# A change to a kernel

A Trainium2 kernel in raw Bass. Each change is traced through the code before it is run; then its result is given, and at the end why.

## The inputs

From the reference program:

~~~python
kernel_name = 'mk_macaron_d1_jaxref_r8_0dc3fc'
~~~

The reference program's inputs, by name, type and shape:

~~~text
L0_attn_hidden_states: float32 [16, 256, 128]
L0_attn_Wq: float32 [128, 128]
L0_attn_Wk: float32 [128, 128]
L0_attn_Wv: float32 [128, 128]
L0_attn_Wo: float32 [128, 128]
L0_ffn_gate_w: float32 [8, 128]
L0_ffn_expert_bias: float32 [8]
L0_ffn_w1: float32 [8, 128, 352]
L0_ffn_w2: float32 [8, 352, 128]
L0_ffn_w3: float32 [8, 128, 352]
~~~

## The kernel

This version passes the check below. Parts that the changes do not touch are left out, as marked.

~~~python
from contextlib import ExitStack
import concourse.bass as bass
import numpy as np
from concourse import mybir
P = 128
BATCH, SEQ, D = 16, 256, 128
HEADS, HD = 16, 8
PAIRS = HEADS // 2
EXPERTS, HIDDEN, TOP_K = 8, 352, 2
TILES = BATCH * SEQ // P
HALVES = 2
TH = TILES // HALVES
NB = BATCH // HALVES
NT = TOP_K * TH + EXPERTS - 1
NP = TOP_K * TH // 2
NS = EXPERTS - 1
NL = NP + NS
HC = -(-HIDDEN // P)
HT = HIDDEN - (HC - 1) * P
WROW = 2 * HIDDEN + HC * D
WRING = 4
LN_EPS = 1e-5
FAR = 1e30
# ... lines 24 to 29 stand in the diff
F32, BF16, I32 = mybir.dt.float32, mybir.dt.bfloat16, mybir.dt.int32
ALU, ACT, AX = mybir.AluOpType, mybir.ActivationFunctionType, mybir.AxisListType
C_ID, C_BEFORE, C_ONES = 0, P, 2 * P
C_REV = 3 * P
# ... lines 34 to 40 stand in the diff
    c[:, C_BEFORE:C_BEFORE + P] = np.triu(np.ones((P, P)), 1)
    c[:, C_ONES:C_ONES + P] = 1
    c[:, C_REV:C_STEP] = EXPERTS - np.arange(EXPERTS)
# ... lines 44 to 54 stand in the diff
def build(nc, x, wq, wk, wv, wo, gate, bias, experts, consts, out):
    with ExitStack() as ctx:
        def sb(name, shape, dt=F32):
            return ctx.enter_context(nc.sbuf_tensor(name, shape, dt))
        def sem(name):
            return ctx.enter_context(nc.semaphore(name))
        X = sb("X", [P, TILES, D])
        CT = sb("CT", [P, C_END])
        WR = sb("WR", [P, WRING, WROW])
        GATE = sb("GATE", [P, EXPERTS])
        BIAS = sb("BIAS", [P, EXPERTS])
        ident = CT[:, C_ID:C_ID + P]
        ones = CT[:, C_ONES:C_ONES + P]
        stats6 = sb("stats6", [P, TH, 6])
        mean, var, rstd, rough = ([sb(f"{n}{h}", [P, TH]) for h in range(HALVES)]
                                  for n in ("mean", "var", "rstd", "rough"))
# ... lines 71 to 77 stand in the diff
        shifted, weight, score = sb("shifted", te3), sb("weight", te3), sb("score", te3)
        biased, found = sb("biased", te3), sb("found", te3)
        chosen = sb("chosen", [P, TOP_K, TH, EXPERTS])
        picked = sb("picked", [P, TOP_K, TH, EXPERTS])
        colmax, total = sb("colmax", [P, TH]), sb("total", [P, TH])
        coef = sb("coef", [P, TOP_K, TH])
        et3 = [P, EXPERTS, TH]
        taken, upto, place = sb("taken", et3), sb("upto", et3), sb("place", et3)
# ... lines 86 to 88 left out
        start, limit, beyond, wrapped = (sb(n, [P, EXPERTS]) for n in ("start", "limit", "beyond", "wrapped"))
        over = sb("over", [P, EXPERTS, TH])
        passed = sb("passed", [P, NL, EXPERTS])
        slot_f = sb("slot_f", [P, TOP_K, TH])
# ... lines 93 to 106 stand in the diff
        xa, xaT = sb("xa", [P, 2, D]), sb("xaT", [P, SEQ])
        split = sb("split", [P, 2, 3, SEQ], BF16)
        resid = sb("resid", [P, 2, SEQ])
        QS = [sb(f"QS{q}", [P, PAIRS, SEQ], BF16) for q in range(3)]
        KS = [sb(f"KS{q}", [P, PAIRS, SEQ], BF16) for q in range(3)]
        V1 = [sb(f"V1_{q}", [P, 2, HEADS, 32]) for q in range(4)]
# ... lines 113 to 117 left out
        rsum, on = sb("rsum", [P, 2, HEADS]), sb("on", [P, 2, D])
        onT = sb("onT", [P, SEQ])
        scratch = nc.dram_tensor("stacks", [2, 2, 2, PAIRS, HD, NTERM, SEQ], BF16).ap()
        banks = ctx.enter_context(nc.psum_tensor("banks", [P, 8, 512], F32))
        PS = [banks[:, b, :] for b in range(8)]
# ... lines 123 to 138 stand in the diff
        s_st = [sem(f"s_st{r}") for r in range(RING)]
        GC = 4
        s_gath = [[sem(f"s_gath{h}_{c}") for c in range(GC)] for h in range(HALVES)]
        s_comb = sem("s_comb")
        s_out = sem("s_out")
        s_xa, s_at, s_ate, s_qk, s_v, s_ve = (sem(n) for n in ("s_xa", "s_at", "s_ate", "s_qk", "s_v", "s_ve"))
        s_hi, s_res, s_mid, s_lo = (sem(n) for n in ("s_hi", "s_res", "s_mid", "s_lo"))
        s_wr = [sem(f"s_wr{q}") for q in range(2)]
        s_stack = [[sem(f"s_stack{q}_{c}") for c in range(2)] for q in range(3)]
        s_mrow = [sem(f"s_mrow{q}") for q in range(3)]
        s_s, s_max, s_nm, s_nmt, s_nmte = (sem(n) for n in ("s_s", "s_max", "s_nm", "s_nmt", "s_nmte"))
        s_sc, s_exp2, s_av, s_ove = (sem(n) for n in ("s_sc", "s_exp2", "s_av", "s_ove"))
        s_ot, s_on, s_ont, s_onte, s_proj, s_add = (sem(n) for n in ("s_ot", "s_on", "s_ont", "s_onte",
                                                                     "s_proj", "s_add"))
        s_wa, s_vzero = sem("s_wa"), sem("s_vzero")
        chain = [0]
        def link(eng, ins):
            chain[0] += 1
            ins.then_inc(s_dve, 1)
            eng.wait_ge(s_dve, chain[0])
        block = ctx.enter_context(nc.Block())
        def norm_stats(eng, h, tiles, mean):
            for t in range(0, TH, 4):
                for i in range(t, t + 4):
# ... lines 163 to 168 stand in the diff
            link(eng, eng.tensor_tensor(var[h][:], stats6[:, :, 2], stats6[:, :, 5], ALU.add))
            yield
            link(eng, eng.tensor_scalar(mean, msum[:], 0.5, None, ALU.mult))
            link(eng, eng.scalar_tensor_tensor(msq[:], mdiff[:], 0.25, mdiff[:], ALU.mult, ALU.mult))
            link(eng, eng.tensor_scalar(var[h][:], var[h][:], 1.0 / D, LN_EPS, ALU.mult, ALU.add))
            eng.tensor_tensor(var[h][:], var[h][:], msq[:], ALU.add).then_inc(s_var, 1)
            yield
        def norm_root(eng, n, h, rstd):
            yield
            eng.wait_ge(s_pow, n + 1)
            link(eng, eng.tensor_tensor(rr[:], rough[h][:], rough[h][:], ALU.mult))
# ... lines 180 to 188 stand in the diff
            yield from norm_root(eng, n, h, rstd[h][:])
# ... lines 190 to 198 stand in the diff
                if k:
                    eng.wait_ge(s_lg, RG * g + k)
                    eng.tensor_copy(logits[:, 4 * k - 4:4 * k, :],
                                    PS[7][:, 0:4 * EXPERTS].rearrange("p (t e) -> p t e", e=EXPERTS))\
                       .then_inc(s_lgread, 1)
                if k + 1 < RG:
                    normed(k + 1)
                for _ in range(6):
                    yield
            eng.wait_ge(s_lg, RG * (g + 1))
# ... lines 209 to 215 stand in the diff
            link(eng, eng.tensor_reduce(colmax[:], logits[:], AX.X, ALU.max))
            yield
            eng.tensor_tensor(shifted[:], logits[:], over_e(colmax[:, :]), ALU.subtract).then_inc(s_shift, 1)
# ... lines 219 to 242 left out
            eng.tensor_reduce(rowsum[:], taken[:], AX.X, ALU.add).then_inc(s_rowsum, 1)
            yield
            for k in range(TOP_K):
# ... lines 246 to 256 stand in the diff
            eng.wait_ge(s_count, g + 1)
            before, counts = PS[7][:, 0:EXPERTS], PS[7][:, EXPERTS:2 * EXPERTS]
            et = [P, EXPERTS, TH]
# ... lines 260 to 277 left out
            link(eng, eng.tensor_scalar(beyond[:], beyond[:], float(P), float(2 * NP * P), ALU.mult, ALU.add))
            link(eng, eng.scalar_tensor_tensor(beyond[:], last_pair[:], -2.0 * P, beyond[:], ALU.mult, ALU.add))
            yield
# ... lines 281 to 287 stand in the diff
            link(eng, eng.tensor_tensor(over[:], over[:], over_te(beyond), ALU.mult))
            yield
            link(eng, eng.tensor_tensor(place[:], place[:], over_te(start), ALU.add))
            link(eng, eng.tensor_tensor(place[:], place[:], over[:], ALU.add))
            yield
            for k in range(TOP_K):
                link(eng, eng.tensor_tensor(picked[:, k], chosen[:, k],
# ... lines 295 to 308 stand in the diff
                                            CT[:, C_TILE + first:C_TILE + last].unsqueeze(2).to_broadcast(ne),
                                            end[:, :].unsqueeze(1).to_broadcast(ne), ALU.is_ge))
            yield
            link(eng, eng.tensor_reduce(expert_f[:], passed[:], AX.X, ALU.add))
# ... lines 313 to 326 stand in the diff
                eng.wait_ge(s_rte, RG * g + k + 1)
                for i in range(4):
                    last = eng.matmul(PS[7][:, i * EXPERTS:(i + 1) * EXPERTS], xrT[:, i, :], GATE[:],
                                      start=True, stop=True)
                last.then_inc(s_lg, 1)
                for _ in range(4):
                    yield
            for _ in range(12):
                yield
            eng.wait_ge(s_rowsum, g + 1)
# ... lines 337 to 343 stand in the diff
            for k in range(RG):
# ... lines 345 to 350 stand in the diff
            eng.activation(weight[:], shifted[:], ACT.Exp).then_inc(s_exp, 1)
            yield
# ... lines 353 to 395 stand in the diff
                g, l, w, row = load_of(i)
                if l == 0:
                    eng.wait_ge(s_expert, g + 1)
                e = eng.value_load(expert[g % HALVES][0:1, l:l + 1], min_val=0, max_val=EXPERTS - 1)
# ... lines 400 to 432 stand in the diff
                n, x, r = w * P, xeT[:, i % 2, 0:w * P], i % WRING
                eng.wait_ge(s_wl[r], 16 * (i // WRING + 1))
                eng.wait_ge(s_xte, i + 1)
                wait(eng, s_act, i - 1)
                for c in range(HC - 1):
                    done = eng.matmul(PS[2 + 2 * (i % 2)][:, c * n:(c + 1) * n], WR[:, r, c * P:(c + 1) * P], x,
                                      start=True, stop=True)
                done.then_inc(s_u1, 1)
                wait(eng, s_hidtail, i)
                for k in range(2):
                    done = eng.matmul(PS[6][0:HT, k * n:(k + 1) * n],
                                      WR[:, r, (k + 1) * HIDDEN - HT:(k + 1) * HIDDEN], x, start=True, stop=True)
                done.then_inc(s_tail, 1)
                wait(eng, s_hid, i - 1)
                for c in range(HC - 1):
                    done = eng.matmul(PS[3 + 2 * (i % 2)][:, c * n:(c + 1) * n],
                                      WR[:, r, HIDDEN + c * P:HIDDEN + (c + 1) * P], x, start=True, stop=True)
                done.then_inc(s_u3, 1)
            def down(i):
                g, l, w, row = load_of(i)
                eng.wait_ge(s_hidtail, i + 1)
                eng.wait_ge(s_hid, i + 1)
                wait(eng, s_ye, i)
                for a in range(w):
                    for c in range(HC):
                        k = P if c < HC - 1 else HT
                        done = eng.matmul(PS[1][:, a * D:(a + 1) * D],
# ... lines 460 to 462 left out
                done.then_inc(s_y, 1)
            turn(first)
            for i in range(first, last + 1):
                if i < last:
                    up(i)
                if i + 1 < last:
# ... lines 469 to 479 stand in the diff
                wait(eng, s_u3, i - 1)
                eng.copy(xeT[:, i % 2, 0:w * P], PS[0][:, 0:w * P]).then_inc(s_xte, 1)
            turned(first)
            for i in range(first, last + 1):
                if i < last:
                    g, l, w, row = load_of(i)
                    n = w * P
                    eng.wait_ge(s_u1, i + 1)
                    wait(eng, s_hid, i - 1)
                    eng.activation(act1[:, i % 2, 0:2 * n], PS[2 + 2 * (i % 2)][:, 0:2 * n], ACT.Silu).then_inc(s_act, 1)
                    eng.wait_ge(s_tail, i + 1)
                    eng.activation(act1[0:HT, i % 2, 2 * n:3 * n], PS[6][0:HT, 0:n], ACT.Silu).then_inc(s_acttail, 1)
                if i + 1 < last:
                    turned(i + 1)
                if i > first:
                    g, l, w, row = load_of(i - 1)
                    r = (i - 1) % RING
# ... lines 497 to 508 stand in the diff
                wait(eng, s_y, i - 1)
                eng.tensor_tensor(hidT[0:HT, i % 2, 2 * n:3 * n], PS[6][0:HT, n:2 * n], act1[0:HT, i % 2, 2 * n:3 * n],
                                  ALU.mult).then_inc(s_hidtail, 1)
                eng.wait_ge(s_u3, i + 1)
# ... lines 513 to 522 stand in the diff
            return (m, pair) if 0 <= m < BATCH else None
        def attention_tensor(eng, side, ticks):
            for n in range(-3, BATCH + 1):
                ahead, nxt, now, done = (0 <= n + 3 < BATCH, 0 <= n + 1 < BATCH, 0 <= n < BATCH, 0 <= n - 1 < BATCH)
                for u in range(PAIRS):
# ... lines 528 to 539 left out
                    if ahead and u == 0:
                        m = n + 3
                        eng.wait_ge(s_xa, 2 * (m + 1))
                        wait(eng, s_ve, m)
                        wait(eng, s_nmte, n + 1)
                        wait(eng, s_add, n - 1)
                        for i in range(2):
                            last = eng.transpose(PS[6][:, i * P:(i + 1) * P], xa[:, i, :], ident)
                        last.then_inc(s_at, 1)
                    if ahead and u == 1:
                        eng.wait_ge(s_ate, n + 4)
                        for part, w in enumerate((WQ, WK)):
                            last = eng.matmul(PS[6][:, part * SEQ:(part + 1) * SEQ], w[:], xaT[:],
                                              start=True, stop=True)
                        last.then_inc(s_qk, 1)
                    if ahead and u == 2:
                        eng.wait_ge(s_res, n + 4)
                        for kt in range(2):
                            last = eng.matmul(PS[6][:, kt * P:(kt + 1) * P], xaT[:, kt * P:(kt + 1) * P], WV[:],
                                              start=True, stop=True)
                        last.then_inc(s_v, 1)
                    if nxt and u == 3:
                        eng.wait_ge(s_nm, n + 2)
                        eng.wait_ge(s_ve, min(n + 4, BATCH))
                        wait(eng, s_add, n - 1)
                        for qt in range(2):
                            last = eng.transpose(PS[6][0:4 * PAIRS, :].bitcast(BF16)[:, qt * P:(qt + 1) * P],
                                                 nm[:, qt, :], identb[:])
                        last.then_inc(s_nmt, 1)
# ... lines 569 to 680 left out
        def attention_vector(eng, side, ticks):
            normed_pair(eng, 0)
            for n in range(-3, BATCH + 1):
                ahead, nxt, now, done = (0 <= n + 3 < BATCH, 0 <= n + 1 < BATCH, 0 <= n < BATCH, 0 <= n - 1 < BATCH)
                for u in range(PAIRS):
# ... lines 686 to 710 left out
                    if u in (4, 5) and done:
                        qt = u - 4
                        eng.wait_ge(s_ot, 2 * n - 1 + qt)
                        sums = PS[6][:, :].rearrange("p (a c) -> p a c", c=32)
                        link(eng, eng.reciprocal(rsum[:, qt, :], sums[:, :, HD]))
                        wait(eng, s_ont, n - 1)
                        eng.tensor_tensor(on[:, qt, :].rearrange("p (a d) -> p a d", d=HD), sums[:, :, 0:HD],
                                          rsum[:, qt, :].unsqueeze(2).to_broadcast([P, HEADS, HD]),
                                          ALU.mult).then_inc(s_on, 1)
                    if u == 6 and 0 <= n + 4 < BATCH:
                        normed_pair(eng, n + 4)
                    if u == 7 and done:
                        eng.wait_ge(s_proj, n)
                        xb = X[:, 2 * n - 2:2 * n, :]
                        eng.tensor_tensor(xb, PS[6][:, 0:SEQ].rearrange("p (q n) -> p q n", q=2), xb,
                                          ALU.add).then_inc(s_add, 1)
                    advance(side, ticks, PAIRS * n + u)
        def attention_sync(eng):
            for n in range(-3, BATCH):
# ... lines 730 to 738 left out
                if n + 3 < BATCH:
# ... lines 740 to 744 left out
                    flat = scratch[w].rearrange("s e r d t n -> s (e r d) t n")
                    for s, reps in ((0, 2), (1, 3)):
                        parts = 6 // reps
                        eng.dma_start(flat[s, :, 0:6, :].rearrange("c (a b) n -> c a (b n)", a=reps),
                                      split[:, s, 0:parts, :].rearrange("c b n -> c (b n)").unsqueeze(1)
                                      .to_broadcast([P, reps, parts * SEQ])).then_inc(s_wr[w], 16)
                    eng.dma_start(flat[0, :, 6, :], split[:, 0, 0, :]).then_inc(s_wr[w], 16)
                    eng.dma_start(flat[1, :, 6, :], split[:, 1, 2, :]).then_inc(s_wr[w], 16)
        def stack(eng, m, c):
            q, w = m % 3, m % 2
            eng.wait_ge(s_wr[w], 64 * (m // 2 + 1))
            wait(eng, s_sc, 2 * (PAIRS * (m - 3) + 4 * (c + 1)))
# ... lines 757 to 763 left out
        def _(sp):
            xv = x.rearrange("(t p) d -> p t d", p=P)
            sp.dma_start(CT[:], consts).then_inc(s_const, 16)
            sp.dma_start(X[:, 0:TH, :], xv[:, 0:TH, :]).then_inc(s_x[0], 16)
# ... lines 768 to 777 stand in the diff
            expert_sync(sp, 0, HALVES * NL)
            attention_sync(sp)
            expert_sync(sp, HALVES * NL, 2 * HALVES * NL)
            for h in range(HALVES):
                for c in range(GC):
                    tiles = slice(h * TH + c * TH // GC, h * TH + (c + 1) * TH // GC)
                    sp.wait_ge(s_comb, GC * (HALVES + h) + c + 1)
                    sp.dma_start(ov[:, tiles, :], X[:, tiles, :]).then_inc(s_out, 16)
# ... lines 786 to 814 stand in the diff
            return 2 if i >= 0 else 0
        def idle(ticks):
            for _ in range(ticks):
# ... lines 818 to 841 stand in the diff
            for _ in side:
                pass
# ... lines 844 to 888 stand in the diff
def kernel(L0_attn_hidden_states, L0_attn_Wq, L0_attn_Wk, L0_attn_Wv, L0_attn_Wo, L0_ffn_gate_w,
           L0_ffn_expert_bias, L0_ffn_w1, L0_ffn_w2, L0_ffn_w3):
    import concourse.bacc as bacc
# ... lines 892 to 897 left out
    def by_expert(w1, w2, w3):
        w1, w2, w3 = (np.asarray(w) for w in (w1, w2, w3))
        rows = np.zeros((EXPERTS, P, WROW), np.float32)
        rows[:, :, 0:HIDDEN] = w1
        rows[:, :, HIDDEN:2 * HIDDEN] = w3
        for c in range(HC):
            part = w2[:, c * P:(c + 1) * P, :]
# ... lines 905 to 920 left out
~~~

## The check

Each version is built for the chip and then run in the instruction-level simulator with its race detector on. The run must end, and the outputs must be finite and agree with the reference within bounds. A version can fail by a data race, a semaphore race, a deadlock, NaN or inf, wrong values, a read of memory that it has not written, or a refusal by the build. The simulator fills memory that was never written with NaN and refuses most reads of bytes that still belong to an earlier tile.

## Change 1, to the kernel above

~~~diff
--- before.py
+++ after.py
@@ -24,6 +24,8 @@
 SIDE = PAIRS * (NB + 1 - 2)
 RG = TH // 4
 RING = 4
+XR = 12
+KT = TOP_K * TH
 NTERM = 7
 STACK = HD * NTERM
 ROWS = 64
@@ -34,7 +36,10 @@
 C_STEP = C_REV + EXPERTS
 C_TILE = C_STEP + TH
 C_SEG = C_TILE + NL
-C_END = C_SEG + EXPERTS * TH
+C_PART = C_SEG + EXPERTS * TH
+C_TOK = C_PART + 1
+C_IOTA = C_TOK + KT
+C_END = C_IOTA + P
 def constants():
     c = np.zeros((P, C_END), np.float32)
     c[:, C_ID:C_ID + P] = np.eye(P)
@@ -44,11 +49,20 @@
     c[:, C_STEP:C_TILE] = P * np.arange(TH)
     c[:, C_TILE:C_TILE + NP] = np.arange(NP)
     c[:, C_TILE + NP:C_SEG] = np.arange(NS)
-    c[:, C_SEG:] = np.tile(np.arange(TH) > 0, EXPERTS)
+    c[:, C_SEG:C_PART] = np.tile(np.arange(TH) > 0, EXPERTS)
+    c[:, C_PART] = np.arange(P)
+    c[:, C_TOK:C_IOTA] = np.tile(P * (1 + np.arange(TH)), TOP_K)
+    c[:, C_IOTA:C_END] = np.arange(P)
     return c
 def wait(eng, sem, value):
     if value > 0:
         eng.wait_ge(sem, value)
+def aside(sides, i):
+    for side, ticks, settle in sides:
+        advance(side, ticks, i)
+        if i == settle:
+            for _ in side:
+                pass
 def advance(side, ticks, i):
     for _ in range(ticks(i)):
         next(side, None)
@@ -71,7 +85,7 @@
         amean, arstd = sb("amean", [P, TILES]), sb("arstd", [P, TILES])
         msum, mdiff, msq, rr = (sb(n, [P, TH]) for n in ("msum", "mdiff", "msq", "rr"))
         half_power = sb("half_power", [P, TH])
-        xr = sb("xr", [P, 8, D])
+        xn = sb("xn", [P, TH, D])
         xrT = sb("xrT", [P, 4, P])
         logits = sb("logits", [P, TH, EXPERTS])
         te3 = [P, TH, EXPERTS]
@@ -93,14 +107,23 @@
         slot = [sb(f"slot{h}", [P, TOP_K, TH], I32) for h in range(HALVES)]
         expert_f = sb("expert_f", [P, NL])
         expert = [sb(f"expert{h}", [P, NL], I32) for h in range(HALVES)]
-        rows = [sb(f"rows{h}", [P, TOP_K, TH, D]) for h in range(HALVES)]
-        xe = sb("xe", [P, RING, 2, D])
+        rows = sb("rows", [P, TOP_K, TH, D])
+        pos, tile_of = sb("pos", [P, KT], I32), sb("tile_of", [P, KT], I32)
+        posb, tileb = sb("posb", [P, KT], BF16), sb("tileb", [P, KT], BF16)
+        partb, rest = sb("partb", [P, 3, KT], BF16), sb("rest", [P, KT])
+        iota = sb("iota", [P, P], BF16)
+        hot = sb("hot", [P, KT, P], BF16)
+        there = sb("there", [P, KT, NT], BF16)
+        brow = sb("brow", [P, 5, KT, NT], BF16)
+        id_f, sum_f = sb("id_f", [P, NT]), sb("sum_f", [P, NT])
+        idx = [sb(f"idx{h}", [P, NT], I32) for h in range(HALVES)]
+        sc = [sb(f"sc{h}", [P, NT]) for h in range(HALVES)]
+        xe = sb("xe", [P, XR, 2, D])
         xeT = sb("xeT", [P, 2, 2 * P])
         act1 = sb("act1", [P, 2, HC * 2 * P])
         hidT = sb("hidT", [P, 2, HC * 2 * P])
         ye = sb("ye", [P, RING, 2, D])
-        zeros = sb("zeros", [P, NT * 32])
-        slots_in = [nc.dram_tensor(f"slots_in{h}", [NT * P, D], F32).ap() for h in range(HALVES)]
+        normed_rows = [nc.dram_tensor(f"normed_rows{h}", [TH * P, D], F32).ap() for h in range(HALVES)]
         slots_out = [nc.dram_tensor(f"slots_out{h}", [NT * P, D], F32).ap() for h in range(HALVES)]
         WQ, WK, WV, WO = (sb(n, [P, D]) for n in ("WQ", "WK", "WV", "WO"))
         identb = sb("identb", [P, P], BF16)
@@ -123,16 +146,17 @@
         s_x = [sem(f"s_x{h}") for h in range(HALVES)]
         s_const = sem("s_const")
         s_wl = [sem(f"s_wl{r}") for r in range(WRING)]
-        s_cleared = [sem(f"s_cleared{h}") for h in range(HALVES)]
-        s_zero = sem("s_zero")
+        s_half = sem("s_half")
         s_dve = sem("s_dve")
         s_var, s_pow = sem("s_var"), sem("s_pow")
         s_xr, s_rt, s_rte, s_lg = sem("s_xr"), sem("s_rt"), sem("s_rte"), sem("s_lg")
         s_shift, s_exp = sem("s_shift"), sem("s_exp")
         s_rowsum, s_count = sem("s_rowsum"), sem("s_count")
-        s_slot, s_rows, s_expert, s_lgread = sem("s_slot"), sem("s_rows"), sem("s_expert"), sem("s_lgread")
-        s_scat = [sem(f"s_scat{h}") for h in range(HALVES)]
-        s_xe = [sem(f"s_xe{r}") for r in range(RING)]
+        s_slot, s_expert, s_lgread = sem("s_slot"), sem("s_expert"), sem("s_lgread")
+        s_xn = [sem(f"s_xn{h}") for h in range(HALVES)]
+        s_hot, s_inv, s_idx, s_brow, s_scores = (sem(n) for n in ("s_hot", "s_inv", "s_idx", "s_brow", "s_scores"))
+        s_xe = [sem(f"s_xe{r}") for r in range(XR)]
+        s_scaled = sem("s_scaled")
         s_xt, s_xte, s_u1, s_tail, s_u3 = sem("s_xt"), sem("s_xte"), sem("s_u1"), sem("s_tail"), sem("s_u3")
         s_act, s_acttail, s_hid, s_hidtail = sem("s_act"), sem("s_acttail"), sem("s_hid"), sem("s_hidtail")
         s_y, s_ye = sem("s_y"), sem("s_ye")
@@ -163,6 +187,8 @@
                     chain[0] += 1
                     eng.bn_stats(stats6[:, i, :], tiles[:, i, :]).then_inc(s_dve, 1)
                 yield
+            yield from norm_sums(eng, h, mean)
+        def norm_sums(eng, h, mean):
             eng.wait_ge(s_dve, chain[0])
             link(eng, eng.tensor_tensor(msum[:], stats6[:, :, 1], stats6[:, :, 4], ALU.add))
             link(eng, eng.tensor_tensor(mdiff[:], stats6[:, :, 1], stats6[:, :, 4], ALU.subtract))
@@ -180,9 +206,17 @@
             link(eng, eng.scalar_tensor_tensor(rr[:], rr[:], -0.5, var[h][:], ALU.mult, ALU.mult))
             link(eng, eng.scalar_tensor_tensor(rstd, rr[:], 1.5, rough[h][:], ALU.add, ALU.mult))
             yield
-        def norm_of_attention(eng, h, n):
+        def finish_half(eng, g, h, n):
+            for c in range(GC):
+                combine_part(eng, g, h, c)
+                yield
+                for i in range(c * TH // GC, (c + 1) * TH // GC):
+                    eng.wait_ge(s_comb, GC * g + c + 1)
+                    chain[0] += 1
+                    eng.bn_stats(stats6[:, i, :], X[:, h * TH + i, :]).then_inc(s_dve, 1)
+                yield
             tiles = slice(h * TH, (h + 1) * TH)
-            yield from norm_stats(eng, h, X[:, tiles, :], amean[:, tiles])
+            yield from norm_sums(eng, h, amean[:, tiles])
             yield from norm_root(eng, n, h, arstd[:, tiles])
         def route_norm(eng, n, h):
             yield from norm_stats(eng, h, X[:, h * TH:(h + 1) * TH, :], mean[h][:])
@@ -190,9 +224,10 @@
         def route_vector(eng, g, h):
             xh = X[:, h * TH:(h + 1) * TH, :]
             def normed(k):
-                wait(eng, s_rt, RG * g + k - 1)
+                if g:
+                    eng.wait_ge(s_xn[(g - 1) % HALVES], 16 * RG * ((g - 1) // HALVES + 1))
                 for i in range(4 * k, 4 * k + 4):
-                    eng.tensor_scalar(xr[:, i % 8, :], xh[:, i, :], mean[h][:, i:i + 1], rstd[h][:, i:i + 1],
+                    eng.tensor_scalar(xn[:, i, :], xh[:, i, :], mean[h][:, i:i + 1], rstd[h][:, i:i + 1],
                                       ALU.subtract, ALU.mult).then_inc(s_xr, 1)
             normed(0)
             for k in range(RG):
@@ -209,7 +244,7 @@
             eng.tensor_copy(logits[:, TH - 4:TH, :],
                             PS[7][:, 0:4 * EXPERTS].rearrange("p (t e) -> p t e", e=EXPERTS))\
                .then_inc(s_lgread, 1)
-            eng.wait_ge(s_lgread, (RG + 1) * g + RG)
+            eng.wait_ge(s_lgread, (RG + 2) * g + RG)
             over_e = lambda a: a.unsqueeze(2).to_broadcast([P, TH, EXPERTS])
             over_t = lambda a: a.unsqueeze(1).to_broadcast([P, TH, EXPERTS])
             rev = over_t(CT[:, C_REV:C_STEP])
@@ -246,11 +281,9 @@
                 link(eng, eng.tensor_tensor(picked[:, k], chosen[:, k], score[:], ALU.mult))
             yield
             link(eng, eng.tensor_reduce(coef[:], picked[:], AX.X, ALU.add))
-            for k in range(TOP_K):
-                link(eng, eng.tensor_tensor(coef[:, k], coef[:, k], rstd[h][:], ALU.mult))
             yield
             flat = lambda a: a[:].rearrange("p e t -> p (e t)")
-            link(eng, eng.tensor_tensor_scan(flat(upto), CT[:, C_SEG:C_END], flat(taken), 0.0,
+            link(eng, eng.tensor_tensor_scan(flat(upto), CT[:, C_SEG:C_PART], flat(taken), 0.0,
                                              ALU.mult, ALU.add))
             link(eng, eng.tensor_tensor(place[:], upto[:], taken[:], ALU.subtract))
             yield
@@ -281,7 +314,7 @@
             link(eng, eng.scalar_tensor_tensor(start[:], start[:], 2.0 * P, before, ALU.mult, ALU.add))
             eng.scalar_tensor_tensor(limit[:], pairs_of[:], 2.0 * P, before, ALU.mult, ALU.subtract)\
                .then_inc(s_lgread, 1)
-            eng.wait_ge(s_lgread, (RG + 1) * (g + 1))
+            eng.wait_ge(s_lgread, (RG + 2) * g + RG + 1)
             yield
             over_te = lambda a: a[:, :].unsqueeze(2).to_broadcast(et)
             link(eng, eng.tensor_tensor(over[:], place[:], over_te(limit), ALU.is_ge))
@@ -295,14 +328,28 @@
                                             place[:].rearrange("p e t -> p t e"), ALU.mult))
             yield
             link(eng, eng.tensor_reduce(slot_f[:], picked[:], AX.X, ALU.add))
-            eng.tensor_copy(slot[h][:], slot_f[:]).then_inc(s_slot, 1)
-            yield
-            for k in range(TOP_K):
-                for i in range(TH):
-                    eng.tensor_scalar(rows[h][:, k, i, :], xh[:, i, :], mean[h][:, i:i + 1],
-                                      coef[:, k, i:i + 1], ALU.subtract, ALU.mult).then_inc(s_rows, 1)
-                    if i % 4 == 3:
-                        yield
+            link(eng, eng.tensor_copy(slot[h][:], slot_f[:]))
+            yield
+            flat_slot = slot[h][:].rearrange("p k t -> p (k t)")
+            eng.tensor_scalar(tile_of[:], flat_slot, 7, None, ALU.arith_shift_right).then_inc(s_slot, 1)
+            eng.tensor_scalar(pos[:], flat_slot, P - 1, None, ALU.bitwise_and).then_inc(s_slot, 1)
+            eng.wait_ge(s_slot, 2 * (g + 1))
+            link(eng, eng.tensor_copy(tileb[:], tile_of[:]))
+            link(eng, eng.tensor_copy(posb[:], pos[:]))
+            yield
+            link(eng, eng.tensor_tensor(there[:], tileb[:].unsqueeze(2).to_broadcast([P, KT, NT]),
+                                        iota[:, 0:NT].unsqueeze(1).to_broadcast([P, KT, NT]), ALU.is_equal))
+            yield
+            eng.tensor_tensor(brow[:, 0], there[:], CT[:, C_TOK:C_IOTA].unsqueeze(2).to_broadcast([P, KT, NT]),
+                              ALU.mult).then_inc(s_hot, 1)
+            eng.tensor_scalar(brow[:, 1], there[:], CT[:, C_PART:C_PART + 1], None, ALU.mult).then_inc(s_hot, 1)
+            yield
+            for c in range(4):
+                part = slice(c * KT // 4, (c + 1) * KT // 4)
+                shape = [P, KT // 4, P]
+                eng.tensor_tensor(hot[:, part, :], iota[:].unsqueeze(1).to_broadcast(shape),
+                                  posb[:, part].unsqueeze(2).to_broadcast(shape), ALU.is_equal).then_inc(s_hot, 1)
+                yield
             for first, last, end in ((0, NP, last_pair), (NP, NL, last_single)):
                 ne = [P, last - first, EXPERTS]
                 link(eng, eng.tensor_tensor(passed[:, first:last, :],
@@ -313,14 +360,38 @@
             link(eng, eng.tensor_scalar(expert_f[:], expert_f[:], float(EXPERTS - 1), None, ALU.min))
             eng.tensor_copy(expert[h][:], expert_f[:]).then_inc(s_expert, 1)
             yield
+            eng.wait_ge(s_inv, g + 1)
+            ids = PS[7][:, 0:2 * NT].rearrange("p (v j) -> p j v", v=2)
+            link(eng, eng.tensor_reduce(id_f[:], ids, AX.X, ALU.add))
+            link(eng, eng.tensor_scalar(id_f[:], id_f[:], -float(P), 0.0, ALU.add, ALU.max))
+            eng.tensor_copy(idx[h][:], id_f[:]).then_inc(s_idx, 1)
+            yield
+            flat_coef = coef[:].rearrange("p k t -> p (k t)")
+            link(eng, eng.tensor_copy(partb[:, 0], flat_coef))
+            link(eng, eng.tensor_tensor(rest[:], flat_coef, partb[:, 0], ALU.subtract))
+            link(eng, eng.tensor_copy(partb[:, 1], rest[:]))
+            link(eng, eng.tensor_tensor(rest[:], rest[:], partb[:, 1], ALU.subtract))
+            link(eng, eng.tensor_copy(partb[:, 2], rest[:]))
+            yield
+            for v in range(3):
+                eng.tensor_tensor(brow[:, 2 + v], there[:], partb[:, v].unsqueeze(2).to_broadcast([P, KT, NT]),
+                                  ALU.mult).then_inc(s_brow, 1)
+                yield
+            for _ in range(3):
+                yield
+            eng.wait_ge(s_scores, g + 1)
+            sums = PS[7][:, 128:128 + 3 * NT].rearrange("p (v j) -> p v j", v=3)
+            eng.tensor_reduce(sc[h][:], sums.rearrange("p v j -> p j v"), AX.X, ALU.add).then_inc(s_lgread, 1)
+            eng.wait_ge(s_lgread, (RG + 2) * (g + 1))
+            yield
         def route_tensor(eng, g):
             for _ in range(10):
                 yield
             for k in range(RG):
                 eng.wait_ge(s_xr, TH * g + 4 * k + 4)
-                wait(eng, s_lgread, (RG + 1) * g + k)
+                wait(eng, s_lgread, (RG + 2) * g + k)
                 for i in range(4):
-                    last = eng.transpose(PS[7][:, i * P:(i + 1) * P], xr[:, 4 * (k % 2) + i, :], ident)
+                    last = eng.transpose(PS[7][:, i * P:(i + 1) * P], xn[:, 4 * k + i, :], ident)
                 last.then_inc(s_rt, 1)
                 yield
                 yield
@@ -337,7 +408,27 @@
             eng.matmul(PS[7][:, 0:EXPERTS], CT[:, C_BEFORE:C_BEFORE + P], rowsum[:], start=True, stop=True)
             eng.matmul(PS[7][:, EXPERTS:2 * EXPERTS], ones, rowsum[:], start=True, stop=True)\
                .then_inc(s_count, 1)
-            yield
+            for _ in range(17):
+                yield
+            eng.wait_ge(s_lgread, (RG + 2) * g + RG + 1)
+            for c in range(4):
+                eng.wait_ge(s_hot, 6 * g + 3 + c)
+                for i in range(c * KT // 4, (c + 1) * KT // 4):
+                    last = eng.matmul(PS[7][:, 0:2 * NT], hot[:, i, :], brow[:, 0:2, i, :],
+                                      start=i == 0, stop=i == KT - 1)
+                if c == 3:
+                    last.then_inc(s_inv, 1)
+                yield
+            for _ in range(6):
+                yield
+            eng.wait_ge(s_brow, 3 * (g + 1))
+            for c in range(4):
+                for i in range(c * KT // 4, (c + 1) * KT // 4):
+                    last = eng.matmul(PS[7][:, 128:128 + 3 * NT], hot[:, i, :], brow[:, 2:5, i, :],
+                                      start=i == 0, stop=i == KT - 1)
+                if c == 3:
+                    last.then_inc(s_scores, 1)
+                yield
         def route_scalar(eng, g):
             for _ in range(11):
                 yield
@@ -345,6 +436,9 @@
                 eng.wait_ge(s_rt, RG * g + k + 1)
                 wait(eng, s_lg, RG * g + k)
                 eng.copy(xrT[:].rearrange("p t n -> p (t n)"), PS[7]).then_inc(s_rte, 1)
+                h = g % HALVES
+                eng.dma_start(normed_rows[h].rearrange("(t p) d -> p t d", p=P)[:, 4 * k:4 * k + 4, :],
+                              xn[:, 4 * k:4 * k + 4, :]).then_inc(s_xn[h], 16)
                 for _ in range(6 if k + 1 < RG else 5):
                     yield
             eng.wait_ge(s_shift, g + 1)
@@ -353,43 +447,49 @@
         def root_gpsimd(eng, n):
             eng.wait_ge(s_var, n + 1)
             eng.tensor_tensor(rough[n % 2][:], var[n % 2][:], half_power[:], ALU.pow).then_inc(s_pow, 1)
-        def scatter_gpsimd(eng, g, h):
-            if g < HALVES:
-                eng.wait_ge(s_cleared[h], 16)
-            eng.wait_ge(s_slot, g + 1)
-            for k in range(TOP_K):
-                for t in range(TH):
-                    if t % 4 == 0:
-                        eng.wait_ge(s_rows, (TOP_K * g + k) * TH + t + 4)
-                    eng.indirect_dma_start(slots_in[h], bass.IndirectOffsetOnAxis(ap=slot[h][:, k, t:t + 1], axis=0),
-                                           rows[h][:, k, t, :], None).then_inc(s_scat[h], 16)
-        def gather_gpsimd(eng, g, h):
-            for r in range(RING):
-                eng.wait_ge(s_st[r], 16 * len(range(r, (g + 1) * NL, RING)))
-            per = TH // GC
-            for c in range(GC):
-                for t in range(c * per, (c + 1) * per):
-                    for k in range(TOP_K):
-                        eng.indirect_dma_start(rows[h][:, k, t, :], None, slots_out[h],
-                                               bass.IndirectOffsetOnAxis(ap=slot[h][:, k, t:t + 1], axis=0))\
-                           .then_inc(s_gath[h][c], 16)
-        def combine_vector(eng, g, h):
-            per = TH // GC
-            for c in range(GC):
-                eng.wait_ge(s_gath[h][c], 16 * TOP_K * per * (g // HALVES + 1))
-                a, b = (rows[h][:, k, c * per:(c + 1) * per, :] for k in range(TOP_K))
-                xc = X[:, h * TH + c * per:h * TH + (c + 1) * per, :]
-                link(eng, eng.tensor_tensor(a, a, b, ALU.add))
-                yield
-                eng.scalar_tensor_tensor(xc, a, 0.5, xc, ALU.mult, ALU.add).then_inc(s_comb, 1)
-                yield
-            eng.wait_ge(s_comb, GC * (g + 1))
         def load_of(i):
             g, j = i // NL, i % NL
             if j % 3 == 2:
                 return g, NP + j // 3, 1, (2 * NP + j // 3) * P
             l = j - (j + 1) // 3
             return g, l, 2, 2 * l * P
+        def tiles_until(i):
+            return sum(load_of(k)[2] for k in range(i + 1))
+        def landed(i):
+            return 16 * sum(load_of(k)[2] for k in range(i % XR, i + 1, XR))
+        def gather_in(eng, g, j):
+            i, h = g * NL + j, g % HALVES
+            _, l, w, row = load_of(i)
+            if j == 0:
+                eng.wait_ge(s_idx, g + 1)
+                eng.wait_ge(s_xn[h], 16 * RG * (g // HALVES + 1))
+            wait(eng, s_xt, i - XR + 1)
+            for a in range(w):
+                tile = row // P + a
+                eng.indirect_dma_start(xe[:, i % XR, a, :], None, normed_rows[h],
+                                       bass.IndirectOffsetOnAxis(ap=idx[h][:, tile:tile + 1], axis=0))\
+                   .then_inc(s_xe[i % XR], 16)
+        def gather_out(eng, g, n):
+            h, t, k = g % HALVES, n // TOP_K, n % TOP_K
+            if n == 0:
+                for r in range(RING):
+                    eng.wait_ge(s_st[r], 16 * len(range(r, (g + 1) * NL, RING)))
+            if n % (KT // GC) == 0:
+                wait(eng, s_comb, GC * (g - 1) + n * GC // KT + 1)
+            eng.indirect_dma_start(rows[:, k, t, :], None, slots_out[h],
+                                   bass.IndirectOffsetOnAxis(ap=slot[h][:, k, t:t + 1], axis=0))\
+               .then_inc(s_gath[h][t * GC // TH], 16)
+        def combine_part(eng, g, h, c):
+            per = TH // GC
+            eng.wait_ge(s_gath[h][c], 16 * TOP_K * per * (g // HALVES + 1))
+            a, b = (rows[:, k, c * per:(c + 1) * per, :] for k in range(TOP_K))
+            xc = X[:, h * TH + c * per:h * TH + (c + 1) * per, :]
+            link(eng, eng.tensor_tensor(a, a, b, ALU.add))
+            eng.scalar_tensor_tensor(xc, a, 0.5, xc, ALU.mult, ALU.add).then_inc(s_comb, 1)
+        def combine(eng, g, h):
+            for c in range(GC):
+                combine_part(eng, g, h, c)
+                yield
         def expert_sync(eng, first, last):
             lag = 2
             def weights(i):
@@ -400,33 +500,23 @@
                 wait(eng, s_y, i - WRING + 1)
                 eng.dma_start(WR[:, i % WRING, :], experts[bass.ds(e, 1), :, :].squeeze(0))\
                    .then_inc(s_wl[i % WRING], 16)
-            def rows_in(i):
-                g, l, w, row = load_of(i)
-                h = g % HALVES
-                if l == 0:
-                    eng.wait_ge(s_scat[h], 16 * TOP_K * TH * (g // HALVES + 1))
-                wait(eng, s_xt, i - RING + 1)
-                eng.dma_start(xe[:, i % RING, 0:w, :],
-                              slots_in[h][row:row + w * P, :].rearrange("(p a) d -> p a d", a=w))\
-                   .then_inc(s_xe[i % RING], 16)
             def rows_out(i):
                 g, l, w, row = load_of(i)
                 eng.wait_ge(s_ye, i + 1)
-                eng.dma_start(slots_out[g % HALVES][row:row + w * P, :].rearrange("(p a) d -> p a d", a=w),
+                eng.dma_start(slots_out[g % HALVES][row:row + w * P, :].rearrange("(a p) d -> p a d", a=w),
                               ye[:, i % RING, 0:w, :]).then_inc(s_st[i % RING], 16)
             for i in range(first, last + lag + 2):
                 if i < last:
                     weights(i)
-                    rows_in(i)
                 if i - lag - 2 >= first:
                     rows_out(i - lag - 2)
-        def expert_tensor(eng, first, last, side, ticks, settle):
+        def expert_tensor(eng, first, last, *sides):
             def turn(i):
                 g, l, w, row = load_of(i)
-                eng.wait_ge(s_xe[i % RING], 16 * (i // RING + 1))
+                eng.wait_ge(s_scaled, tiles_until(i))
                 wait(eng, s_xte, i)
                 for a in range(w):
-                    done = eng.transpose(PS[0][:, a * P:(a + 1) * P], xe[:, i % RING, a, :], ident)
+                    done = eng.transpose(PS[0][:, a * P:(a + 1) * P], xe[:, i % XR, a, :], ident)
                 done.then_inc(s_xt, 1)
             def up(i):
                 g, l, w, row = load_of(i)
@@ -469,11 +559,8 @@
                     turn(i + 1)
                 if i > first:
                     down(i - 1)
-                advance(side, ticks, i)
-                if i == settle:
-                    for _ in side:
-                        pass
-        def expert_scalar(eng, first, last, side, ticks, settle):
+                aside(sides, i)
+        def expert_scalar(eng, first, last, *sides):
             def turned(i):
                 g, l, w, row = load_of(i)
                 eng.wait_ge(s_xt, i + 1)
@@ -497,12 +584,19 @@
                     eng.wait_ge(s_y, i)
                     wait(eng, s_st[r], 16 * ((i - 1) // RING))
                     eng.copy(ye[:, r, 0:w, :].rearrange("p a d -> p (a d)"), PS[1][:, 0:w * D]).then_inc(s_ye, 1)
-                advance(side, ticks, i)
-                if i == settle:
-                    for _ in side:
-                        pass
-        def expert_vector(eng, first, last, side, ticks, settle):
+                aside(sides, i)
+        def expert_vector(eng, first, last, *sides):
+            def scaled(i):
+                g, l, w, row = load_of(i)
+                eng.wait_ge(s_xe[i % XR], landed(i))
+                for a in range(w):
+                    x, tile = xe[:, i % XR, a, :], row // P + a
+                    eng.tensor_scalar(x, x, sc[g % HALVES][:, tile:tile + 1], None, ALU.mult).then_inc(s_scaled, 1)
+            scaled(first)
+            scaled(first + 1)
             for i in range(first, last):
+                if i + 2 < last:
+                    scaled(i + 2)
                 g, l, w, row = load_of(i)
                 n = w * P
                 eng.wait_ge(s_acttail, i + 1)
@@ -513,10 +607,7 @@
                 eng.wait_ge(s_act, i + 1)
                 eng.tensor_tensor(hidT[:, i % 2, 0:2 * n], PS[3 + 2 * (i % 2)][:, 0:2 * n], act1[:, i % 2, 0:2 * n],
                                   ALU.mult).then_inc(s_hid, 1)
-                advance(side, ticks, i)
-                if i == settle:
-                    for _ in side:
-                        pass
+                aside(sides, i)
         scale = float(HD) ** -0.5
         def maxima_of(n, u):
             m, pair = n + 1 + (u >= 3), (u + 5) % PAIRS
@@ -768,10 +859,6 @@
             sp.dma_start(GATE[:], gate).then_inc(s_const, 16)
             sp.dma_start(BIAS[:], bias.partition_broadcast(P)).then_inc(s_const, 16)
             sp.dma_start(X[:, TH:TILES, :], xv[:, TH:TILES, :]).then_inc(s_x[1], 16)
-            sp.wait_ge(s_zero, 1)
-            for h in range(HALVES):
-                sp.dma_start(slots_in[h].rearrange("(p r) d -> p (r d)", p=P).rearrange("p (a n) -> p a n", a=4),
-                             zeros[:, :].unsqueeze(1).to_broadcast([P, 4, NT * 32])).then_inc(s_cleared[h], 16)
             for w, a in ((WQ, wq), (WK, wk), (WV, wv), (WO, wo)):
                 sp.dma_start(w[:], a).then_inc(s_wa, 16)
             ov = out.rearrange("(t p) d -> p t d", p=P)
@@ -786,29 +873,51 @@
             sp.wait_ge(s_out, 16 * HALVES * GC)
         @block.gpsimd
         def _(pool):
-            pool.memset(zeros[:], 0.0).then_inc(s_zero, 1)
-            pool.memset(half_power[:], -0.5).then_inc(s_zero, 1)
-            pool.wait_ge(s_zero, 2)
+            pool.memset(half_power[:], -0.5).then_inc(s_half, 1)
+            pool.wait_ge(s_half, 1)
             root_gpsimd(pool, 0)
-            root_gpsimd(pool, 1)
-            scatter_gpsimd(pool, 0, 0)
-            scatter_gpsimd(pool, 1, 1)
-            gather_gpsimd(pool, 0, 0)
-            root_gpsimd(pool, 2)
-            gather_gpsimd(pool, 1, 1)
-            root_gpsimd(pool, 3)
-            root_gpsimd(pool, 4)
-            scatter_gpsimd(pool, 2, 0)
-            root_gpsimd(pool, 5)
-            scatter_gpsimd(pool, 3, 1)
-            gather_gpsimd(pool, 2, 0)
-            gather_gpsimd(pool, 3, 1)
+            pool.wait_ge(s_pow, 1)
+            for q in range(3):
+                for e in range(2):
+                    pool.memset(KS[q][ROWS * e + STACK // 32 * 32:ROWS * (e + 1)], 1.0).then_inc(s_vzero, 1)
+                    pool.wait_ge(s_vzero, 2 * q + e + 1)
+            for q in range(4):
+                pool.memset(V1[q][:, :, :, HD:32], 0.0).then_inc(s_vzero, 1)
+            pool.wait_ge(s_vzero, 10)
+            for q in range(4):
+                pool.memset(V1[q][:, :, :, HD:HD + 1], 1.0).then_inc(s_vzero, 1)
+            pool.wait_ge(s_vzero, 14)
+            for g in (0, 2):
+                for j in range(NL):
+                    gather_in(pool, g, j)
+                    if g == 0 and j == 5:
+                        root_gpsimd(pool, 1)
+                    if g == 2 and j == XR - 1:
+                        root_gpsimd(pool, 5)
+                for j in range(XR):
+                    gather_in(pool, g + 1, j)
+                n = 0
+                for j in range(XR, NL):
+                    for _ in range(3):
+                        if n < KT:
+                            gather_out(pool, g, n)
+                            n += 1
+                    gather_in(pool, g + 1, j)
+                for n in range(n, KT):
+                    gather_out(pool, g, n)
+                if g == 0:
+                    root_gpsimd(pool, 2)
+                for n in range(KT):
+                    gather_out(pool, g + 1, n)
+                if g == 0:
+                    root_gpsimd(pool, 3)
+                    root_gpsimd(pool, 4)
         def none(i):
             return 0
-        def late(i):
-            return 2 * int(i >= NL + 13)
-        def often(i):
-            return 0 if i >= 3 * NL else 4 if i % NL < NL // 2 else 5
+        def early(g):
+            return lambda i: 6 if g * NL <= i < (g + 1) * NL else 0
+        def late(g):
+            return lambda i: int(i - g * NL in (8, 10, 12, 14, 16, 18, 21, 22))
         def in_attention(i):
             if i < PAIRS * (NB + 1):
                 return int(i >= 2 * PAIRS)
@@ -818,24 +927,22 @@
                 yield
         @block.scalar
         def _(act):
-            for g in range(HALVES):
-                for _ in route_scalar(act, g):
-                    pass
-            expert_scalar(act, 0, HALVES * NL, idle(0), none, -1)
+            for _ in route_scalar(act, 0):
+                pass
+            expert_scalar(act, 0, HALVES * NL, (route_scalar(act, 1), early(0), NL - 3))
             side = chained(idle(SIDE), route_scalar(act, 2))
             attention_scalar(act, side, in_attention)
             for _ in side:
                 pass
-            expert_scalar(act, HALVES * NL, 2 * HALVES * NL, route_scalar(act, 3), often, 3 * NL - 3)
+            expert_scalar(act, HALVES * NL, 2 * HALVES * NL, (route_scalar(act, 3), early(2), 3 * NL - 3))
         @block.tensor
         def _(pe):
             pe.wait_ge(s_const, 48)
-            for g in range(HALVES):
-                for _ in route_tensor(pe, g):
-                    pass
-            expert_tensor(pe, 0, HALVES * NL, idle(0), none, -1)
+            for _ in route_tensor(pe, 0):
+                pass
+            expert_tensor(pe, 0, HALVES * NL, (route_tensor(pe, 1), early(0), NL - 3))
             pe.wait_ge(s_wa, 64)
-            pe.wait_ge(s_vzero, 10)
+            pe.wait_ge(s_vzero, 14)
             pe.wait_ge(s_ye, HALVES * NL)
             side = chained(idle(SIDE), route_tensor(pe, 2))
             attention_tensor(pe, side, in_attention)
@@ -844,45 +951,39 @@
             pe.wait_ge(s_exp2, 2 * PAIRS * BATCH)
             pe.wait_ge(s_ove, 2 * BATCH)
             pe.wait_ge(s_add, BATCH)
-            expert_tensor(pe, HALVES * NL, 2 * HALVES * NL, route_tensor(pe, 3), often, 3 * NL - 3)
+            expert_tensor(pe, HALVES * NL, 2 * HALVES * NL, (route_tensor(pe, 3), early(2), 3 * NL - 3))
         @block.vector
         def _(dve):
             dve.wait_ge(s_const, 48)
+            link(dve, dve.tensor_copy(identb[:], ident))
+            link(dve, dve.tensor_copy(iota[:], CT[:, C_IOTA:C_END]))
             dve.wait_ge(s_x[0], 16)
             for _ in route_norm(dve, 0, 0):
                 pass
-            side = route_norm(dve, 1, 1)
-            for step, _ in enumerate(route_vector(dve, 0, 0)):
-                if step == 0:
-                    dve.wait_ge(s_x[1], 16)
-                next(side, None)
-            for _ in route_vector(dve, 1, 1):
+            for _ in route_vector(dve, 0, 0):
                 pass
-            for q in range(3):
-                for e in range(2):
-                    dve.memset(KS[q][ROWS * e + STACK // 32 * 32:ROWS * (e + 1)], 1.0).then_inc(s_vzero, 1)
-            for q in range(4):
-                dve.memset(V1[q][:, :, :, HD:32], 0.0).then_inc(s_vzero, 1)
-            dve.wait_ge(s_vzero, 10)
-            for q in range(4):
-                link(dve, dve.memset(V1[q][:, :, :, HD:HD + 1], 1.0))
-            link(dve, dve.tensor_copy(identb[:], ident))
-            side = chained(combine_vector(dve, 0, 0), norm_of_attention(dve, 0, 2))
-            expert_vector(dve, 0, HALVES * NL, side, late, -1)
-            for _ in side:
+            dve.wait_ge(s_x[1], 16)
+            done = finish_half(dve, 0, 0, 2)
+            expert_vector(dve, 0, HALVES * NL,
+                          (chained(route_norm(dve, 1, 1), route_vector(dve, 1, 1)), early(0), NL - 3),
+                          (done, late(1), -1))
+            for _ in done:
                 pass
-            side = chained(combine_vector(dve, 1, 1), norm_of_attention(dve, 1, 3),
-                           idle(SIDE - 2 * GC - TH // 4 - 4), route_norm(dve, 4, 0),
+            side = chained(finish_half(dve, 1, 1, 3),
+                           idle(SIDE - 2 * GC - 4), route_norm(dve, 4, 0),
                            route_vector(dve, 2, 0))
             attention_vector(dve, side, in_attention)
             for _ in side:
                 pass
             dve.wait_ge(s_add, BATCH)
-            side = chained(route_norm(dve, 5, 1), route_vector(dve, 3, 1))
-            expert_vector(dve, HALVES * NL, 2 * HALVES * NL, side, often, 3 * NL - 3)
-            for h in range(HALVES):
-                for _ in combine_vector(dve, 2 + h, h):
-                    pass
+            done = combine(dve, 2, 0)
+            expert_vector(dve, HALVES * NL, 2 * HALVES * NL,
+                          (chained(route_norm(dve, 5, 1), route_vector(dve, 3, 1)), early(2), 3 * NL - 3),
+                          (done, late(3), -1))
+            for _ in done:
+                pass
+            for _ in combine(dve, 3, 1):
+                pass
 def chained(*programs):
     for p in programs:
         yield from p
~~~

### Trace

**Step 1, hunks in order.**
- Constants: XR=12, KT=32. CT gains C_PART=559, C_TOK=560, C_IOTA=592, C_END=720. `aside` takes several side programs.
- Buffers: `xr` becomes `xn`. `rows` loses its per-half copy. `pos`, `tile_of`, `hot`, `there`, `brow`, `partb`, `idx` and `sc` are added. `xe` has 12 slots, `zeros` is gone, and `normed_rows` replaces `slots_in`.
- Semaphores: `s_xn`, `s_hot`, `s_inv`, `s_idx`, `s_brow`, `s_scores`, `s_scaled` and `s_half` are added. `s_scat`, `s_rows`, `s_cleared` and `s_zero` go.
- `norm_sums` is split out, and `finish_half` joins combine and statistics.
- Routing builds an inverse permutation in PSUM bank 7; lgread is now 6 per group.
- ACT stores `xn` to DRAM.
- Pool gathers into `xe`, and gathers results into `rows`.
- `rows_out` uses "(a p)". DVE scales `xe`. The KS/V1 memsets move to Pool. Route 1 runs beside expert group 0.

**Step 2, numbers of the inverse permutation.** slot = 128·tile + pos. `hot` is one-hot in pos, `there` in tile (0..38). `brow[:,0]` holds 128·(1+t), at most 2048, and `brow[:,1]` holds p ≤ 127; both are exact in bf16. Row pos of the product is 128(1+t)+p, and after `-float(P)` and max 0 it is 128t+p, the row order of `"(t p) d -> p t d"`. An empty slot gives 0-128, clamped to row 0, with score 0, so it contributes finite zeros. The output layout `"(a p) d -> p a d"` agrees with the slot formula. The coefficient travels as three bf16 parts, so nearly all of fp32 remains. Dropping `coef*rstd` is balanced by `xn` already containing rstd.

**Step 3, bank 7.** Do ids (columns 0:78) collide with the counts? PE waits for `(RG + 2) * g + RG + 1`, incremented by the `limit` instruction. Scores use 128:245 with `start=i == 0`, which clears the bank's bits, but ids are complete and linked out before the `s_brow` increments. The next group's transposes at k=0 wait for 6(g+1), which includes the `sc` read. Experts use banks 0 to 6. Each group is a single open accumulation, so no bits are lost.

**Step 4, xn and normed_rows.** Group 1 overwrites `xn` after `s_xn[0] >= 64`, group 2 after `s_xn[1] >= 64`, group 3 after `s_xn[0] >= 128`. These are full totals, so no partial DMA count can satisfy them. PE's reads of the old `xn` precede `s_lg`, on which DVE has waited. The ACT DMA is behind `s_rt`, itself behind `s_xr`. The gather waits for `16 * RG * (g // HALVES + 1)`.

**Step 5, xe ring.** Load 12 waits s_xt ≥ 1, load 22 waits 11, load 23 waits 12. `landed(i)` sums the widths over one slot; the next user of a slot is issued only after its predecessor's transpose, hence after landing. Scaling is in place; PE waits for `tiles_until(i)`. `scaled(23)` runs at i=21, after the settle at 20, so `sc[1]` and `idx[1]` exist.

**Step 6, ticks of route 1 (six per load).** The norm takes ticks 1–8. Ticks and loads:
- DVE `normed(0)`, `normed(1)` tick 9; PE transposes tick 11; ACT copy tick 12: all i=1.
- PE lg 13, DVE copy 15, PE transpose 17: i=2. Then 19/21/23 in i=3, 25/27/29 in i=4, 31/33 in i=5. DVE shift is 34, ACT exp 35: i=5.
- PE waits on rowsum at 47; the DVE yields between 34 and there are left out.
- PE inverse products at 64–67 and scores at 74–77. On DVE, the distance from the first `hot` to the last `brow` is 10 ticks, matching PE's 64 to 74; the ids wait is then 70 (PE finished at 67) and the score wait 78 (PE at 77).

The internal spacing agrees. Whether the first `hot` is really at 64 depends on omitted lines. If it is, each wait is met in the same load or an earlier one.

**Step 7, Pool order.** root 1 comes after gather j=5, none of which needs s_xt; DVE asks for `s_pow` at tick 8, i=1. Loads 23..34 need s_idx 2 (i=11), then `gather_out(0,0)` needs all 23 stores, which needs work only up to i=23, already gathered. After that three outs alternate with one load: load 35 needs s_xt 24 and load 45 needs 34. DVE asks for combine part 0 at i=31; eight outs are ready before j=14, which needs s_xt 25. Part 3 at i=44 needs n=31, issued by j=22. root 5 after twelve gathers of group 2 needs DVE tick 6, in load 46, whose data is among the twelve. No cycle appears.

**Step 8, rows and slots_out.** Group 1 refills part c after `GC * (g - 1) + n * GC // KT + 1`, that is s_comb 1,2,3,4 for c=0..3. Can `s_st[r]` be met by later stores? The `ye` copy waits for the previous store of its slot, so increments on one semaphore are ordered.

**Step 9, finish_half.** stats6 and msum are shared with route_norm, but route 1 settles at i=20 and this starts at i=31. `norm_sums` waits on `chain[0]`. The side length is 8+2+2+44=56, equal to SIDE. Half 1's statistics end at tick 28, before `normed_pair(8)` at n=4, u=6 (38).

**Step 10, moved memsets.** Readers of KS and V1 used to be ordered through DVE's program. Pool now waits for `s_vzero` 14 before any gather; DVE waits on `s_xe` from those gathers, so everything downstream of DVE is still ordered. PE waits for 14. The zero and one writes of V1 are separated by the wait for 10. GpSimd touches only SBUF here.

**Step 11, operands and space.** `hot` and `brow` are both bf16; the integer shift and mask use I32 in and out. The PSUM reads have a single PSUM input. Space: hot 8192, there 2496, brow 12480, xn +4096, xe +8192, minus 16384 for rows and 4992 for zeros, plus small items: about 16 KiB more. The printed buffers come to roughly 178 KiB; the attention exponent tiles are in omitted lines, so the total cannot be formed.

**Step 12, weighing.** No fault was found. The remaining risks are tick alignment through unprinted yields and the unprinted space total. The riskiest access is the Pool memset of KS/V1 against attention, closed by `pool.wait_ge(s_vzero, 14)` ahead of the gathers. The forecast is a pass.

Verdict before the run: it passes the check (chance of passing: 80 in 100).

### Result

The version passed the check. It also gave the right result on a Trainium2 chip.

## Why change 1 passed

A near version failed with a data race:

~~~text
RaceCondition: Serialization hazard (Pool instruction with Q7 core 2 writing SBUF partitions 32-47 then Pool instruction with Q7 core 0 writing SBUF partitions 32-47): the earlier instruction is Pool instruction #5 and engine Pool is only synchronized with Pool instructions through #4 when the current instruction issues; two Q7 cores both reading, or both writing, the same 16 SBUF partitions at the same time can corrupt data and hang the Pool engine (seen on trn2 hardware). Make the Pool engine wait for the earlier instruction's completion before it issues the current one.
Earlier instruction:
[cut]
~~~

From that version to this one:

~~~diff
--- before.py
+++ after.py
@@ -875,19 +875,22 @@
         def _(pool):
             pool.memset(half_power[:], -0.5).then_inc(s_half, 1)
+            pool.wait_ge(s_half, 1)
+            root_gpsimd(pool, 0)
+            pool.wait_ge(s_pow, 1)
             for q in range(3):
                 for e in range(2):
                     pool.memset(KS[q][ROWS * e + STACK // 32 * 32:ROWS * (e + 1)], 1.0).then_inc(s_vzero, 1)
+                    pool.wait_ge(s_vzero, 2 * q + e + 1)
             for q in range(4):
                 pool.memset(V1[q][:, :, :, HD:32], 0.0).then_inc(s_vzero, 1)
-            pool.wait_ge(s_half, 1)
-            root_gpsimd(pool, 0)
             pool.wait_ge(s_vzero, 10)
             for q in range(4):
                 pool.memset(V1[q][:, :, :, HD:HD + 1], 1.0).then_inc(s_vzero, 1)
-            gather_in(pool, 0, 0)
-            root_gpsimd(pool, 1)
+            pool.wait_ge(s_vzero, 14)
             for g in (0, 2):
-                for j in range(1 if g == 0 else 0, NL):
+                for j in range(NL):
                     gather_in(pool, g, j)
+                    if g == 0 and j == 5:
+                        root_gpsimd(pool, 1)
                     if g == 2 and j == XR - 1:
                         root_gpsimd(pool, 5)
~~~

It could most easily have broken in the memsets moved to Pool. `STACK // 32 * 32` is 32, so the KS memsets start at partition 32 or 96. Counted from the start partition, Q7 core 0 then serves 32-47 or 96-111. Operands that start at 0, such as `half_power` and V1, put core 2 on 32-47 and core 6 on 96-111.

The rule comes from the message: two Q7 cores must not both write, or both read, the same 16 partitions at once. The GPSIMD page adds that consecutive Pool instructions are no barrier between cores.

The near version issued the KS memsets straight after `pool.memset(half_power[:], -0.5)`, with no wait between. The message reports core 2, then core 0, writing partitions 32-47. The earlier instruction is likely the `half_power` memset and the later one the first KS memset, since the names are cut.

Here `pool.wait_ge(s_half, 1)` and, after the power operation, `pool.wait_ge(s_pow, 1)` precede KS. `pool.wait_ge(s_vzero, 2 * q + e + 1)` ends each KS memset before the next instruction, including the first V1 memset. `pool.wait_ge(s_vzero, 14)` comes before the gathers.

The version passed the simulator and, separately, gave the right result on a chip.

The trace in hindsight. The forecast was right. Step 10 looked at the moved memsets but, as to order, checked only their readers and V1's zeros against its ones. It never mapped Q7 cores to partitions, so the waits on `s_pow` and after each KS memset went unexamined.

Step 7 is false in "before j=14, which needs s_xt 25": load 37 waits for 26, and 25 belongs to j=13.

Step 9 is false in "end at tick 28": twelve ticks starting at index 16 end at 27, still before 38.

Step 6 rested on omitted yields and step 11 on omitted buffers. The pass settles that the build finds space and that no deadlock occurs, not the exact tick of the first `hot`.

To carry over. When compute work moves to Pool, list each operand's start partition. Where two Pool instructions, neighbouring or not, start at different partitions and both write, or both read, the same 16 with different Q7 cores, find the completion wait or an explicit drain between them.
